# A change to a kernel

A Trainium2 kernel in raw Bass. Each change is traced through the code before it is run; then its result is given, and at the end why.

## The inputs

From the reference program:

~~~python
kernel_name = 'mk_conv_preact_d4_conv_nchw16_e4bbe3'
~~~

The reference program's inputs, by name, type and shape:

~~~text
x: float32 [16, 16, 256, 256]
L0_conv_weight: float32 [16, 16, 3, 3]
L1_conv_W1: float32 [4, 1, 3, 3]
L1_conv_b1: float32 [4]
L1_conv_Wred: float32 [1, 4, 1, 1]
L1_conv_bred: float32 [1]
L1_conv_Wspan: float32 [9, 1, 1, 1]
L1_conv_bspan: float32 [9]
L1_conv_W2: float32 [16, 64, 3, 3]
L1_conv_b2: float32 [16]
L1_conv_Weca: float32 [3]
L2_conv_w: float32 [16]
L2_conv_b: float32 [1]
~~~

## The kernel

This version passes the check below. Parts that the changes do not touch are left out, as marked.

~~~python
from contextlib import ExitStack
import concourse.bass as bass
from concourse import mybir
IMAGES, CHANNELS, SIDE = 16, 16, 256
FEATURES = 4
BLOCK = 8
BLOCKS = SIDE // BLOCK
HALF = BLOCKS // 2
STEPS = HALF // 2
PAD = SIDE + 2
PIXELS = SIDE * SIDE
PAIRS = BLOCKS // 2
P = 128
GROUPS = 4
ROW_N = CHANNELS * PAD
ROW_F = FEATURES * CHANNELS * PAD
ROWS_S = SIDE + 2
MISH_TOP = 20.0
XSLOTS = 3
def build(nc, x, consts, n_scr, f_scr, s_scr, out):
    f32 = mybir.dt.float32
    ALU = mybir.AluOpType
    ACT = mybir.ActivationFunctionType
    AX = mybir.AxisListType
    ctx = ExitStack()
    with ctx:
        def sb(name, shape):
            return ctx.enter_context(nc.sbuf_tensor(name, shape, f32))
        def sem(name):
            return ctx.enter_context(nc.semaphore(name))
# ... lines 31 to 34 left out
        gt = sb("gt", [P, 2, ROW_N])
        halo = [t[0:96, 0:HALF * SIDE].rearrange("p (b w) -> p b w", w=SIDE) for t in (near, gt[:, 0, :])]
        e_one = [e_tile[:, :, :]]
        e_two = [e_tile[:, :, :], gt[:, 0, 0:9 * PAD].rearrange("p (t w) -> p t w", w=PAD)]
# ... lines 39 to 44 left out
        ct = sb("ct", [P, 512])
# ... lines 46 to 60 left out
        bnx, bn1, bn3 = (sb(n, [P, PAIRS, 6]) for n in ("bnx", "bn1", "bn3"))
        mvh, gsh, tvh = sb("mvh", [P, 2]), sb("gsh", [P, 4]), sb("tvh", [P, 4])
        mvt, gst, tvt = sb("mvt", [P, 2]), sb("gst", [P, 4]), sb("tvt", [P, 4])
        rs = [sb(f"rs{k}", [P, 2]) for k in range(4)]
        nb0 = sb("nb0", [P, 1])
        sv_new, sv_mid, sv = sb("sv_new", [P, 4]), sb("sv_mid", [P, 4]), sb("sv", [P, 4])
        msum = sb("msum", [P, PAIRS])
        gsum = sb("gsum", [P, PAIRS])
# ... lines 69 to 88 left out
        gm3 = sb("gm3", [P, 4])
        psum = ctx.enter_context(nc.psum_tensor("psum", [P, 8, 512], f32))
# ... lines 91 to 96 left out
        x_stats, x1_stats, x3_stats = sem("x_stats"), sem("x1_stats"), sem("x3_stats")
        stat_ready, group_ready, var_ready, rstd_ready = (
            [sem(f"{n}_{k}") for k in range(4)] for n in ("stat_ready", "group_ready", "var_ready", "rstd_ready"))
        w0_ready, bias0_ready = sem("w0_ready"), sem("bias0_ready")
        l0_summed, l0_used = sem("l0_summed"), sem("l0_used")
        n_coef, n_made = sem("n_coef"), sem("n_made")
        n_stored = [sem("n_stored_even"), sem("n_stored_odd")]
        SIDES = ("top", "bottom")
# ... lines 105 to 110 left out
        f_stored = [[sem(f"f_{s}_stored_{p}") for p in range(2)] for s in SIDES]
# ... lines 112 to 114 left out
        ti_stored = [sem("ti_even_stored"), sem("ti_odd_stored")]
        e_loaded = [sem("e_even_loaded"), sem("e_odd_loaded")]
        c_summed, c_clamped, c_step, c_gate, c_used = sem("c_summed"), sem("c_clamped"), sem("c_step"), sem("c_gate"), sem("c_used")
        pool_ready, logit_ready, gexp_ready = sem("pool_ready"), sem("logit_ready"), sem("gexp_ready")
        wl_ready, bias2_ready = sem("wl_ready"), sem("bias2_ready")
        z_summed, z_used = sem("z_summed"), sem("z_used")
        ext_ready, ext_turned, ext_wide, lim_ready = sem("ext_ready"), sem("ext_turned"), sem("ext_wide"), sem("lim_ready")
        coef2_ready, y_summed, y_used, y_added = sem("coef2_ready"), sem("y_summed"), sem("y_used"), sem("y_added")
        x2_made, leaky_made = sem("x2_made"), sem("leaky_made")
        acc_added = sem("acc_added")
        swap_summed, coef3_ready, out_stored = sem("swap_summed"), sem("coef3_ready"), sem("out_stored")
        out_made = [sem("out_top_made"), sem("out_bottom_made")]
        passed = {name: sem(name + "_passed") for name in ("sync", "gpsimd", "tensor", "vector")}
        CREDITS = ((l0_used, 2), (z_used, 4), (y_used, 2), (y_added, 4), (c_used, 1), (c_summed, 1), (f_summed[0], 1),
                   (f_summed[1], 1), (f_made[0], 1), (f_made[1], 1), (q_made, 1), (q_summed, 3), (ab_summed, 4), (ti_made, 1),
                   (f_stored[0][0], 16), (f_stored[0][1], 16), (f_stored[1][0], 16), (f_stored[1][1], 16),
                   (ti_stored[0], 16), (ti_stored[1], 16), (out_stored, 16), (coef3_ready, 1))
        CHAIN = (7, 27)
        MADE = 5
        def hold(eng, name, on, value):
            eng.wait_ge(on, value)
            eng.sem_inc(passed[name], 1)
        def rounds(phase_a, phase_b, eng):
            phase_b(None, 0)
            phase_a(0, None, 1)
            phase_b(None, 1)
            with eng.Fori(1, IMAGES - 1) as r:
                phase_a(r, r - 1, r + 1)
                phase_b(r - 1, r + 1)
            phase_a(IMAGES - 1, IMAGES - 2, None)
            phase_b(IMAGES - 2, None)
            phase_a(None, IMAGES - 1, None)
            phase_b(IMAGES - 1, None)
        def steps(step, i, eng):
            if i is None:
                with eng.Fori(0, STEPS) as h:
                    for u in range(2):
                        step(h, u, False, False)
                return
            for u in range(2):
                step(0, u, True, False)
            with eng.Fori(1, STEPS) as h:
                for u in range(2):
                    step(h, u, False, False)
            for u in range(2):
                step(STEPS, u, False, True)
        def behind(i, h, u, first, last):
            if i is None:
                return h, u
            if (first and u == 0) or (last and u == 1):
                return None
            return (h, 0) if u else (h - 1, 1)
        def blocks(img, b, n):
            return xt[:, bass.ds((img % XSLOTS) * BLOCKS + b, n), 1:SIDE + 1]
        block = ctx.enter_context(nc.Block())
        @block.sync
        def _(sp):
# ... lines 172 to 175 left out
            for dst, src in loads:
                sp.dma_start(dst, src).then_inc(consts_in, 16)
            def load_x(n, h, u):
                if not (isinstance(n, int) and n == 0 and h == 0):
                    hold(sp, "sync", x_loaded[u], (n * STEPS + h) * 32)
                for k in range(2):
                    b = h * 4 + (2 * u + k)
                    src = x[bass.ds(n, 1), :, bass.ds(b * BLOCK, BLOCK), :]
                    sp.dma_start(xt[:, bass.ds((n % XSLOTS) * BLOCKS + b, 1), 1:SIDE + 1].rearrange("p b w -> p (b w)"),
                                 bass.AP(src.tensor, src.offset, [[SIDE, BLOCK], [PIXELS, CHANNELS], [1, SIDE]])
                                 ).then_inc(x_loaded[u], 16)
            def load_halo(n, half):
                b0 = (n % XSLOTS) * BLOCKS + half * HALF
                wrap = (n % XSLOTS) * BLOCKS + (1 - half) * (BLOCKS - 1)
                for dx in range(3):
# ... lines 191 to 196 left out
                    for at, b, rows, src, n_blocks in parts:
                        sp.dma_start(halo[half][at:at + 16, b:b + n_blocks, :],
                                     rows[:, bass.ds(src, n_blocks), cols]).then_inc(halo_loaded[half], 16)
            def store_top(i, h, u):
                hold(sp, "sync", f_made[0], i * HALF + h * 2 + u + 2)
                rows = f_scr[bass.ds((h * 2 + u) * BLOCK + 1, BLOCK), :]
                sp.dma_start(rows.rearrange("r (f p c) -> p (r f) c", f=FEATURES, p=4),
                             ft[:, 2 * u, :, :].rearrange("p g w -> p (g w)")).then_inc(f_stored[0][u], 16)
            def store_bottom(i, h, u):
                hold(sp, "sync", f_made[1], i * HALF + h * 2 + u + 2)
                rows = s_scr[bass.ds((i % 2) * ROWS_S + (h * 2 + u + HALF) * BLOCK + 1, BLOCK), :]
                rows = rows.rearrange("r (f w) -> (r f) w", f=FEATURES)
                sp.dma_start(rows[:, 15 * PAD:16 * PAD], ft[0:32, 2 * u + 1, 0, :]).then_inc(f_stored[1][u], 16)
                sp.dma_start(rows[:, 0:3 * PAD], ft[0:32, 2 * u + 1, 1:4, :].rearrange("p g w -> p (g w)")).then_inc(f_stored[1][u], 16)
                sp.dma_start(rows[:, 3 * PAD:15 * PAD].rearrange("r (p c) -> p r c", p=3),
                             ft[32:128, 2 * u + 1, :, :].rearrange("p g w -> p (g w)")).then_inc(f_stored[1][u], 16)
            def store_ti(i, h, u):
                hold(sp, "sync", ti_made, (i * HALF + h * 2 + u + 1) * 2 + 1)
                rows = s_scr[bass.ds((i % 2) * ROWS_S + (h * 2 + u) * BLOCK + 1, BLOCK), :]
                sp.dma_start(rows.rearrange("r (f p c) -> p (r f) c", f=FEATURES, p=4),
                             ti[:, u, :, :].rearrange("p g w -> p (g w)")).then_inc(ti_stored[u], 16)
            def load_e(c, h, u, buffers):
                hold(sp, "sync", c_summed, c * PAIRS + h * 2 + u + 2 - len(buffers))
                src = s_scr[bass.ds((c % 2) * ROWS_S + (h * 2 + u) * 2 * BLOCK, 18), :].rearrange("(m r) (c w) -> (r c) m w", r=2, w=PAD)
                sp.dma_start(buffers[u % len(buffers)], src).then_inc(e_loaded[u], 16)
            def shuffled_stored(c):
                for u in range(2):
                    hold(sp, "sync", f_stored[1][u], (c + 1) * STEPS * 48 + 16)
                    hold(sp, "sync", ti_stored[u], (c + 1) * STEPS * 16 + 16)
            def phase_a(i, c, n):
                if i is None:
                    shuffled_stored(c)
                def step(h, u, first, last):
                    if i is None:
                        load_e(c, h, u, e_two)
                        return
                    if not last:
                        store_top(i, h, u)
                        if n is not None:
                            if first and u == 0 and not isinstance(n, int):
                                hold(sp, "sync", out_stored, (n - 2) * 128 + 16)
                            load_x(n, h, u)
                        if c is not None and not (first and u == 0):
                            load_e(c, h, u, e_one)
                        store_bottom(i, h, u)
                    if last and u == 0 and n is not None:
                        hold(sp, "sync", x_wrapped, (n + 1) * 2)
                        hold(sp, "sync", f_summed[1], (i + 1) * HALF + 1)
                        if c is not None:
                            hold(sp, "sync", c_summed, (c + 1) * PAIRS + 1)
                        load_halo(n, 0)
                        hold(sp, "sync", ab_summed, (i * HALF + HALF - 1) * 2 + 4)
                        load_halo(n, 1)
                    if not first:
                        store_ti(i, h - 1, u)
                steps(step, i, sp)
            def phase_b(t, n):
                if n is not None:
                    for k in range(4):
                        hold(sp, "sync", n_made, n * 6 + (2, 4, 5, 6)[k])
                        sp.dma_start(n_scr[8 * BLOCK * k + 1:8 * BLOCK * (k + 1) + 1, :]
                                     .rearrange("(b r) (c w) -> (r c) b w", r=BLOCK, c=CHANNELS),
                                     n_stage[:, k % 2, 0:8, :]).then_inc(n_stored[k % 2], 16)
                if n is not None and not (isinstance(n, int) and n == 0):
                    shuffled_stored(n - 1)
                    load_e(n - 1, 0, 0, e_one)
                if t is not None:
                    for half in range(2):
                        hold(sp, "sync", out_made[half], (t + 1) * HALF)
                    for r in range(BLOCK):
                        sp.dma_start(out[bass.ds(t, 1), :, r:SIDE:BLOCK, :].rearrange("a c b w -> (a c) b w"),
                                     xt[16 * r:16 * r + 16, bass.ds((t % XSLOTS) * BLOCKS, BLOCKS), 1:SIDE + 1]).then_inc(out_stored, 16)
            for k in range(PAIRS):
                load_x(0, k // 2, k % 2)
# ... lines 271 to 281 left out
        def _(pool):
# ... lines 283 to 289 left out
            def rstd(img, k, src):
                hold(pool, "gpsimd", var_ready[k], img + 1)
                nc.gpsimd.tensor_tensor(rs[k][:, :], src[:, 2:4], expo[:, :], ALU.pow).then_inc(rstd_ready[k], 1)
            def load_r(i, h, u, half):
                hold(pool, "gpsimd", f_summed[half], i * HALF + h * 2 + u + 1)
                src = n_scr[bass.ds((h * 2 + u + half * HALF) * BLOCK, BLOCK + 2), :]
                pool.dma_start(rt[0:120, half, 0:GROUPS * PAD - 2],
                               bass.AP(src.tensor, src.offset, [[1, 3], [GROUPS * PAD, 40], [1, GROUPS * PAD - 2]])
                               ).then_inc(r_loaded[half], 16)
            def load_g(i, h, u, last):
                hold(pool, "gpsimd", f_stored[0][u], (i * STEPS + h + 1) * 16 + 16)
                if u == 0:
                    hold(pool, "gpsimd", f_stored[0][1], (i * STEPS + h + 1) * 16 + 16)
                elif not last:
                    hold(pool, "gpsimd", f_stored[0][0], (i * STEPS + h + 2) * 16 + 16)
                hold(pool, "gpsimd", ab_summed, (i * HALF + h * 2 + u) * 2 + 2)
                src = f_scr[bass.ds((h * 2 + u) * BLOCK, BLOCK + 2), :]
                pool.dma_start(gt[0:120, u, 0:ROW_N - 2],
                               bass.AP(src.tensor, src.offset, [[1, 3], [ROW_N, 40], [1, ROW_N - 2]])).then_inc(g_loaded[u], 16)
            def phase_a(i, c, n):
                if i is None:
                    prepare(c, n)
                    return
                def step(h, u, first, last):
                    if first and u == 0:
                        hold(pool, "gpsimd", n_stored[0], i * 32 + 16)
                    if first and u == 1:
                        hold(pool, "gpsimd", n_stored[1], (i + 1) * 32)
                    if not last:
                        load_r(i, h, u, 0)
                        if first and u == 0:
                            hold(pool, "gpsimd", n_stored[1], i * 32 + 16)
                            hold(pool, "gpsimd", n_stored[0], (i + 1) * 32)
                        load_r(i, h, u, 1)
                    if not first:
                        load_g(i, h - 1, u, last)
                    if last and u == 1:
                        prepare(c, n)
                steps(step, i, pool)
            def prepare(t, n):
                if n is not None:
                    rstd(n, 0, tvh)
                if t is not None:
                    rstd(t, 2, tvt)
            def phase_b(t, n):
                if t is not None:
                    nc.gpsimd.memset(acc[:, :], 0.0).then_inc(acc_added, 1)
                    with pool.Fori(0, 4) as m:
                        for u in range(4):
# ... lines 339 to 341 left out
                            nc.gpsimd.tensor_tensor(acc[:, :].rearrange("p (b w) -> p b w", w=SIDE), acc[:, :].rearrange("p (b w) -> p b w", w=SIDE),
                                                    blocks(t, 2 * k, 2), ALU.add).then_inc(acc_added, 1)
                if n is not None:
                    rstd(n, 1, tvh)
                if t is not None:
                    rstd(t, 3, tvt)
            prepare(None, 0)
            rounds(phase_a, phase_b, pool)
        @block.tensor
        def _(pe):
            pe.wait_ge(consts_in, 144)
            pe.wait_ge(const_made, MADE)
            def group_stats(img, k, small, mv, mats):
                pe.wait_ge(stat_ready[k], img + 1)
                for m, mat in enumerate(mats):
                    last = nc.tensor.matmul(small[:, 2 * m:2 * m + 2], avg[:, mat, :], mv[:, :], start=True, stop=True)
                last.then_inc(group_ready[k], 1)
            def conv1(i, h, u, half):
                pe.wait_ge(r_loaded[half], (i * HALF + h * 2 + u + 1) * 16)
                pe.wait_ge(f_made[half], i * HALF + h * 2 + u + 1)
                for g in range(2):
                    rhs = rt[0:121, half, :].rearrange("p (c w) -> p c w", w=PAD)[:, 2 * g:2 * g + 2, 0:SIDE]
                    last = nc.tensor.matmul(psum[:, 2 * half + g, :], w1[0:121, :], rhs, start=True, stop=True)
                last.then_inc(f_summed[half], 1)
            def reduce(i, h, u, g):
                pe.wait_ge(f_made[1], i * HALF + h * 2 + u + 2)
                pe.wait_ge(q_made, (i * HALF + h * 2 + u) * 2 + g + 1)
                nc.tensor.matmul(psum[:, 4, :], wq[:, :], ft[:, 2 * u + 1, 2 * g:2 * g + 2, 1:SIDE + 1],
                                 start=True, stop=True).then_inc(q_summed, 1)
            def spans(i, h, u, g):
                pe.wait_ge(g_loaded[u], (i * STEPS + h + 1) * 16)
                pe.wait_ge(ti_made, (i * HALF + h * 2 + u) * 2 + g + 1)
                for k in range(2):
                    for pl in range(4):
                        rhs = gt[0:120, u, :].rearrange("p (c w) -> p c w", w=PAD)[:, 4 * pl + 2 * g:4 * pl + 2 * g + 2, 0:SIDE]
                        last = nc.tensor.matmul(psum[32 * pl:32 * pl + 32, 5 + k, :], wab[0:120, k, :], rhs, start=True, stop=True)
                last.then_inc(ab_summed, 1)
            def conv2(c, h, u, buffers):
                pe.wait_ge(e_loaded[u], (c * STEPS + h + 1) * 16)
                pe.wait_ge(c_used, c * PAIRS + h * 2 + u + 1)
                for k in range(6):
                    for s in range(4):
                        rhs = buffers[u % len(buffers)][:, s + k // 3:s + k // 3 + 5:4, k % 3:k % 3 + SIDE]
                        last = nc.tensor.matmul(psum[32 * s:32 * s + 32, 7, :], w2[:, k, :], rhs, start=(k == 0), stop=(k == 5))
                last.then_inc(c_summed, 1)
            def head_groups(n):
                if n is not None:
                    group_stats(n, 0, small_h, mvh, (0, 1))
            def head_bias(n):
                if n is not None:
                    pe.wait_ge(w0_ready, (n + 1) * 4)
                    for k in range(3):
                        nc.tensor.matmul(small_h[:, 8:9], w0s[:, k, :], gsh[:, 0:1], start=(k == 0), stop=False)
                    nc.tensor.matmul(small_h[:, 8:9], w0s[0:96, 3, :], gsh[0:96, 2:3], start=False, stop=True).then_inc(bias0_ready, 1)
            def tail_logit(t):
                if t is not None:
                    pe.wait_ge(pool_ready, t + 1)
                    nc.tensor.matmul(small_t[:, 0:1], avg[:, 4, :], pooled[:, 0:1], start=True, stop=True).then_inc(logit_ready, 1)
            def tail_groups(t):
                if t is not None:
                    group_stats(t, 2, small_t, mvt, (0,))
            def tail_bias(t):
                if t is not None:
                    pe.wait_ge(wl_ready, (t + 1) * 2)
                    nc.tensor.matmul(small_t[:, 4:5], wl[:, :], ab[:, 1:2], start=True, stop=True).then_inc(bias2_ready, 1)
            def phase_a(i, c, n):
                def step(h, u, first, last):
                    lag = behind(i, h, u, first, last)
                    if i is not None:
                        if not last:
                            conv1(i, h, u, 0)
                            conv1(i, h, u, 1)
                        if lag:
                            reduce(i, *lag, 0)
                    if c is not None and lag:
                        if first:
                            pe.wait_ge(coef3_ready, c + 1)
                        conv2(c, *lag, e_two if i is None else e_one)
                    if last and u == 0:
                        head_groups(n)
                    if i is not None:
                        if not first:
                            spans(i, h - 1, u, 0)
                        if last and u == 1:
                            tail_logit(c)
                        if lag:
                            reduce(i, *lag, 1)
                        if not first:
                            spans(i, h - 1, u, 1)
                    if last and u == 0:
                        head_bias(n)
                    if last and u == 1:
                        tail_groups(c)
                if i is None:
                    hold(pe, "tensor", coef3_ready, c + 1)
                steps(step, i, pe)
                if i is None:
                    tail_logit(c)
                    tail_groups(c)
            def phase_b(t, n):
                if n is not None:
                    hold(pe, "tensor", chain[0], n * CHAIN[0] + 4)
                    hold(pe, "tensor", halo_loaded[0], (n + 1) * 144)
                def layer0(n, half, q, u):
                    pe.wait_ge(l0_used, n * PAIRS + 8 * half + q + 1)
                    for k in range(3):
                        rhs = xt[:, bass.ds((n % XSLOTS) * BLOCKS + half * HALF + 2 * q, 2), k:k + SIDE]
                        nc.tensor.matmul(psum[:, u, :], w0s[:, k, :], rhs, start=(k == 0), stop=False)
                    nc.tensor.matmul(psum[:, u, :], w0s[0:96, 3, :], halo[half][:, bass.ds(2 * q, 2), :],
                                     start=False, stop=True).then_inc(l0_summed, 1)
                def layer2(t, half, m, u):
                    for v in range(2):
                        k = m * 4 + (2 * u + v)
                        if half == 0:
                            pe.wait_ge(z_used, (t * PAIRS + k) * 2 + 2)
                        else:
                            pe.wait_ge(y_used, t * PAIRS + k + 1)
                        nc.tensor.matmul(psum[:, 2 + v, :], wls[:, :], blocks(t, 2 * k, 2),
                                         start=True, stop=True).then_inc((z_summed, y_summed)[half], 1)
# ... lines 461 to 502 left out
        def _(act):
# ... lines 504 to 506 left out
            def mish_gate(buf, wait_on, wait_at, done, step_sem, at, total=None):
                act.wait_ge(wait_on, wait_at)
                nc.scalar.activation(buf, buf, ACT.Exp).then_inc(step_sem, 1)
                act.wait_ge(step_sem, at + 1)
                nc.scalar.activation(buf, buf, ACT.Square, bias=1.0).then_inc(step_sem, 1)
                act.wait_ge(step_sem, at + 2)
                nc.scalar.activation(buf, buf, ACT.Ln, bias=0.5, scale=0.5).then_inc(step_sem, 1)
                act.wait_ge(step_sem, at + 3)
                nc.scalar.activation(buf, buf, ACT.Exp, scale=-1.0, accum_out=total).then_inc(done, 1)
            def features(i, h, u, half):
                mish_gate(mt[:, half, :], f_clamped[half], i * HALF + h * 2 + u + 1, f_gate[half], f_step,
                          (i * HALF + h * 2 + u) * 6 + 3 * half)
            def reduced(i, h, u, g, old):
                act.wait_ge(q_summed, (i * HALF + h * 2 + u) * 2 + g + 4)
                if old:
                    act.wait_ge(ti_made, (i * HALF + h * 2 + u - 1) * 2 + 1)
                nc.scalar.activation(qt[:, u, g * 512:(g + 1) * 512], psum[:, 4, :], ACT.Relu,
                                     bias=bcol[:, 0:1]).then_inc(q_made, 1)
            def wrap(n):
                for u in range(2):
                    act.wait_ge(x_loaded[u], (n + 1) * STEPS * 32)
                b = bass.ds((n % XSLOTS) * BLOCKS, BLOCKS)
                nc.scalar.activation(xt[:, b, 0:1], xt[:, b, SIDE:SIDE + 1], ACT.Copy).then_inc(x_wrapped, 1)
                nc.scalar.activation(xt[:, b, SIDE + 1:SIDE + 2], xt[:, b, 1:2], ACT.Copy).then_inc(x_wrapped, 1)
            def prepare(t, n):
                if t is not None:
                    act.wait_ge(logit_ready, t + 1)
                    nc.scalar.activation(gexp[:, :], small_t[:, 0:1], ACT.Exp, scale=1.0 / PIXELS).then_inc(gexp_ready, 1)
            def phase_a(i, c, n):
                def step(h, u, first, last):
                    if last and u == 0 and n is not None:
                        wrap(n)
                    lag = behind(i, h, u, first, last)
                    if i is not None and not last:
                        features(i, h, u, 0)
                    if i is not None and lag:
                        reduced(i, *lag, 0, not first)
                    if i is not None and not last:
                        features(i, h, u, 1)
                    if c is not None and lag:
                        at, tile = lag
                        mish_gate(ct[:, :], c_clamped, c * PAIRS + at * 2 + tile + 1, c_gate, c_step,
                                  (c * PAIRS + at * 2 + tile) * 3, total=gsum[:, bass.ds(at * 2 + tile, 1)])
                    if i is not None and lag:
                        reduced(i, *lag, 1, not first)
                    if last and u == 0:
                        prepare(c, n)
                steps(step, i, act)
                if i is None:
                    prepare(c, n)
# ... lines 557 to 586 left out
        def _(dve):
            V = nc.vector
# ... lines 589 to 593 left out
            HEAD, TAIL = 0, 1
            def link(side, img, ins):
                linked[side] += 1
                ins.then_inc(chain[side], 1)
                hold(dve, "vector", chain[side], img * CHAIN[side] + linked[side])
            def second_moment(k, src, dst):
                V.tensor_copy(dst[:, 0:1], src[:, 0:1])
                V.scalar_tensor_tensor(out=dst[:, 1:2], in0=src[:, 0:1], scalar=src[:, 0:1], in1=src[:, 1:2],
                                       op0=ALU.mult, op1=ALU.add).then_inc(stat_ready[k], 1)
            def aggregate(side, img, done, bn, dst):
                hold(dve, "vector", done, (img + 1) * PAIRS)
                link(side, img, V.bn_aggr(dst, bn[:, :, :].rearrange("p a b -> p (a b)")))
            def group_rstd(side, img, k, sets):
                small, gs, tv = ((small_h, gsh, tvh), (small_t, gst, tvt))[side]
                dve.wait_ge(group_ready[k], img + 1)
                link(side, img, V.tensor_copy(gs[:, 0:2 * sets], small[:, 0:2 * sets]))
                for s in range(sets):
                    last = V.scalar_tensor_tensor(out=tv[:, s:s + 1], in0=gs[:, 2 * s:2 * s + 1], scalar=gs[:, 2 * s:2 * s + 1],
                                                  in1=gs[:, 2 * s + 1:2 * s + 2], op0=ALU.mult, op1=ALU.subtract)
                link(side, img, last)
                V.tensor_scalar(tv[:, 2:2 + sets], tv[:, 0:sets], -1.0, 1e-5, ALU.mult, ALU.add).then_inc(var_ready[k], 1)
                dve.wait_ge(rstd_ready[k], img + 1)
            def clamp(i, h, u, half):
                dve.wait_ge(f_summed[half], i * HALF + h * 2 + u + 2)
                V.tensor_scalar(mt[:, half, :], psum[:, 2 * half:2 * half + 2, :].rearrange("p a b -> p (a b)"),
                                MISH_TOP, None, ALU.min).then_inc(f_clamped[half], 1)
            def features(i, h, u, half):
                dve.wait_ge(f_gate[half], i * HALF + h * 2 + u + 1)
                dve.wait_ge(f_stored[half][u], (i * STEPS + h) * (16, 48)[half] + 16)
                if half:
                    dve.wait_ge(q_summed, (i * HALF + h * 2 + u) * 2 + 1)
                for g in range(2):
                    last = V.scalar_tensor_tensor(
                        out=ft[:, 2 * u + half, 2 * g:2 * g + 2, 1:SIDE + 1],
                        in0=mt[:, half, 512 * g:512 * g + 512].rearrange("p (c w) -> p c w", w=SIDE), scalar=1.0,
                        in1=psum[:, 2 * half + g, :].rearrange("p (c w) -> p c w", w=SIDE),
                        op0=ALU.subtract, op1=ALU.mult, reverse0=True)
                last.then_inc(f_made[half], 1)
            def inverted(i, h, u, g):
                if g == 0:
                    dve.wait_ge(q_made, (i * HALF + h * 2 + u + 1) * 2 + 1)
                    dve.wait_ge(ti_stored[u], (i * STEPS + h) * 16 + 16)
                dve.wait_ge(ab_summed, (i * HALF + h * 2 + u) * 2 + g + 5)
                dst = ti[:, u, 2 * g:2 * g + 2, 1:SIDE + 1]
                V.tensor_tensor(dst, psum[:, 5, :].rearrange("p (c w) -> p c w", w=SIDE),
                                qt[:, u, 512 * g:512 * g + 512].rearrange("p (c w) -> p c w", w=SIDE),
                                ALU.mult).then_inc(ab_mult, 1)
                dve.wait_ge(ab_mult, (i * HALF + h * 2 + u) * 2 + g + 1)
                V.tensor_tensor(dst, psum[:, 6, :].rearrange("p (c w) -> p c w", w=SIDE), dst, ALU.add).then_inc(ti_made, 1)
            def head_moments(n):
                linked[HEAD] = 0
                if n is not None:
                    aggregate(HEAD, n, x_stats, bnx, mvh[:, :])
                    V.scalar_tensor_tensor(out=mvh[:, 1:2], in0=mvh[:, 0:1], scalar=mvh[:, 0:1], in1=mvh[:, 1:2],
                                           op0=ALU.mult, op1=ALU.add).then_inc(stat_ready[0], 1)
            def head_weights(n):
                if n is not None:
                    group_rstd(HEAD, n, 0, 2)
                    for k in range(3):
                        V.tensor_scalar(w0s[:, k, :], w0[:, k, :], rs[0][:, 0:1], None, ALU.mult).then_inc(w0_ready, 1)
                    V.tensor_scalar(w0s[:, 3, :], w0[:, 3, :], rs[0][:, 1:2], None, ALU.mult).then_inc(w0_ready, 1)
            def head_bias(n):
                if n is not None:
                    dve.wait_ge(bias0_ready, n + 1)
                    link(HEAD, n, V.tensor_scalar(nb0[:, :], small_h[:, 8:9], -1.0, None, ALU.mult))
            def tail_pool(t, n):
                linked[TAIL] = 0
                if t is not None:
                    link(TAIL, t, V.tensor_copy(sv[:, :], sv_mid[:, :]))
                if t is None or n is not None or not (isinstance(t, int) and t == IMAGES - 1):
                    V.tensor_copy(sv_mid[:, :], sv_new[:, :])
                if t is not None:
                    dve.wait_ge(c_used, (t + 1) * PAIRS + 1)
                    link(TAIL, t, V.reduce_sum(pooled[:, 0:1], msum[:, :], AX.X))
                    link(TAIL, t, V.reduce_sum(pooled[:, 1:2], gsum[:, :], AX.X))
                    link(TAIL, t, V.tensor_scalar(pooled[:, 1:2], pooled[:, 1:2], -float(PIXELS // BLOCK), bcol[:, 2:3], ALU.add, ALU.mult))
                    V.tensor_scalar(pooled[:, 0:1], pooled[:, 0:1], pooled[:, 1:2], None, ALU.add).then_inc(pool_ready, 1)
            def tail_gate(t):
                if t is not None:
                    dve.wait_ge(gexp_ready, t + 1)
                    link(TAIL, t, V.tensor_scalar(gate[:, :], gexp[:, :], 1.0, None, ALU.add))
                    link(TAIL, t, V.reciprocal(gate[:, :], gate[:, :]))
                    V.tensor_scalar(ad[:, 0:1], gate[:, :], sv[:, 2:3], 1.0, ALU.mult, ALU.add)
                    link(TAIL, t, V.tensor_scalar(ad[:, 1:2], gate[:, :], sv[:, 3:4], None, ALU.mult))
                    V.tensor_scalar(mvt[:, 0:1], sv[:, 0:1], ad[:, 0:1], ad[:, 1:2], ALU.mult, ALU.add)
                    link(TAIL, t, V.tensor_scalar(mvt[:, 1:2], sv[:, 1:2], ad[:, 0:1], ad[:, 0:1], ALU.mult, ALU.mult))
                    V.scalar_tensor_tensor(out=mvt[:, 1:2], in0=mvt[:, 0:1], scalar=mvt[:, 0:1], in1=mvt[:, 1:2],
                                           op0=ALU.mult, op1=ALU.add).then_inc(stat_ready[2], 1)
            def tail_weights(t):
                if t is not None:
                    group_rstd(TAIL, t, 2, 1)
                    link(TAIL, t, V.tensor_scalar(ab[:, 0:1], rs[2][:, 0:1], ad[:, 0:1], None, ALU.mult))
                    V.tensor_scalar(ab[:, 1:2], ad[:, 1:2], gst[:, 0:1], rs[2][:, 0:1], ALU.subtract, ALU.mult).then_inc(wl_ready, 1)
                    V.tensor_scalar(wls[:, :], wl[:, :], ab[:, 0:1], None, ALU.mult).then_inc(wl_ready, 1)
                    dve.wait_ge(bias2_ready, t + 1)
                    link(TAIL, t, V.tensor_scalar(nb2[:, :], small_t[:, 4:5], bcol[:, 1:2], None, ALU.add))
            def phase_a(i, c, n):
                def step(h, u, first, last):
                    lag = behind(i, h, u, first, last)
                    if i is not None and not last:
                        clamp(i, h, u, 0)
                        clamp(i, h, u, 1)
                    if n is not None and not first:
                        pairs = () if last and u else (u, 1) if last else (u,)
                        for p in pairs:
                            dve.wait_ge(x_loaded[p], (n * STEPS + h) * 32)
                            k = (h - 1) * 2 + p
                            V.bn_stats(bnx[:, bass.ds(k, 1), :], blocks(n, 2 * k, 2)).then_inc(x_stats, 1)
                    if last and u == 0:
                        head_moments(n)
                    if last and u == 1:
                        tail_pool(c, n)
                    if i is not None and not last:
                        features(i, h, u, 0)
                    if c is not None and lag:
                        at, tile = lag
                        dve.wait_ge(c_summed, c * PAIRS + at * 2 + tile + 2)
                        V.tensor_scalar(ct[:, :], psum[:, 7, :], bcol[:, 2:3], MISH_TOP, ALU.add, ALU.min).then_inc(c_clamped, 1)
                    if i is not None and not first:
                        inverted(i, h - 1, u, 0)
                    if last and u == 0:
                        head_weights(n)
                    if last and u == 1:
                        tail_gate(c)
                    if i is not None and not last:
                        features(i, h, u, 1)
                    if c is not None and lag:
                        dve.wait_ge(c_gate, c * PAIRS + at * 2 + tile + 1)
                        V.scalar_tensor_tensor(out=ct[:, :], in0=ct[:, :], scalar=1.0, in1=psum[:, 7, :],
                                               op0=ALU.subtract, op1=ALU.mult,
                                               accum_out=msum[:, bass.ds(at * 2 + tile, 1)]).then_inc(c_used, 1)
                    if i is not None and not first:
                        inverted(i, h - 1, u, 1)
                    if last and u == 1:
                        head_bias(n)
                        tail_weights(c)
                steps(step, i, dve)
                if i is None:
                    tail_pool(c, n)
                    tail_gate(c)
                    tail_weights(c)
            def phase_b(t, n):
                if n is not None:
                    hold(dve, "vector", halo_loaded[1], (n + 1) * 144)
                for half in range(2):
# ... lines 739 to 772 left out
                    if t is not None and half == 0:
# ... lines 774 to 790 left out
                        V.tensor_scalar(binv[:, :], nb2[:, :], inv[:, :], None, ALU.mult)
                        link(TAIL, t, V.tensor_scalar(cst[:, :], lim[:, 3:4], inv[:, :], -1.0, ALU.mult, ALU.mult))
                        V.tensor_scalar(cst[:, :], cst[:, :], ad[:, 1:2], None, ALU.add).then_inc(coef2_ready, 1)
                if n is not None:
                    aggregate(HEAD, n, x1_stats, bn1, sv_new[:, 0:2])
                    second_moment(1, sv_new, mvh)
                    group_rstd(HEAD, n, 1, 1)
                    V.tensor_copy(sv_new[:, 2:3], rs[1][:, 0:1])
                    V.scalar_tensor_tensor(out=sv_new[:, 3:4], in0=gsh[:, 0:1], scalar=-1.0, in1=rs[1][:, 0:1],
                                           op0=ALU.mult, op1=ALU.mult).then_inc(n_coef, 1)
                if t is not None:
                    aggregate(TAIL, t, x3_stats, bn3, mvt[:, :])
                    V.scalar_tensor_tensor(out=mvt[:, 1:2], in0=mvt[:, 0:1], scalar=mvt[:, 0:1], in1=mvt[:, 1:2],
                                           op0=ALU.mult, op1=ALU.add).then_inc(stat_ready[3], 1)
                    group_rstd(TAIL, t, 3, 1)
                    V.tensor_scalar(gm3[:, 0:1], gst[:, 0:1], -1.0, None, ALU.mult)
                    link(TAIL, t, V.tensor_scalar(gm3[:, 1:2], small_t[:, 2:3], -float(SIDE), None, ALU.mult))
                    V.tensor_scalar(gm3[:, 2:3], gm3[:, 0:1], rs[3][:, 0:1], None, ALU.mult)
                    dve.wait_ge(swap_summed, t + 1)
                    link(TAIL, t, V.tensor_copy(half_sum[:, :], psum[:, 5, 0:SIDE]))
                    link(TAIL, t, V.scalar_tensor_tensor(out=vs[:, :], in0=psum[:, 5, SIDE:2 * SIDE], scalar=gm3[:, 1:2], in1=half_sum[:, :],
                                                         op0=ALU.add, op1=ALU.add))
                    for b in range(BLOCKS):
                        last = V.scalar_tensor_tensor(out=junk[b].rearrange("p (b w) -> p b w", b=1), in0=blocks(t, b, 1), scalar=gm3[:, 0:1],
# ... lines 815 to 818 left out
                    V.tensor_scalar(osc[:, :], dots[:, :], rs[3][:, 0:1], 1.0, ALU.mult, ALU.add)
                    V.tensor_scalar(obi[:, :], dots[:, :], gm3[:, 2:3], None, ALU.mult).then_inc(coef3_ready, 1)
                    hold(dve, "vector", coef3_ready, t + 2)
                    for b in range(HALF):
                        V.tensor_scalar(blocks(t, b, 1), blocks(t, b, 1), osc[:, b:b + 1], obi[:, b:b + 1],
                                        ALU.mult, ALU.add).then_inc(out_made[0], 1)
                assert linked[HEAD] == (0 if n is None else CHAIN[HEAD]), linked
                assert linked[TAIL] == (0 if t is None else CHAIN[TAIL]), linked
# ... lines 827 to 897 left out
def kernel(x, L0_conv_weight, L1_conv_W1, L1_conv_b1, L1_conv_Wred, L1_conv_bred, L1_conv_Wspan, L1_conv_bspan,
# ... lines 899 to 907 left out
    x_ap = nc.dram_tensor("x_dram", [IMAGES, CHANNELS, SIDE, SIDE], f32, kind="ExternalInput").ap()
    consts = {}
    for name, a in _weights(*weights).items():
        arrays[name + "_dram"] = a
        consts[name] = nc.dram_tensor(name + "_dram", a.shape, f32, kind="ExternalInput").ap()
    n_scr = nc.dram_tensor("normalised", [SIDE + 2, ROW_N], f32, kind="Internal").ap()
    f_scr = nc.dram_tensor("top_features", [SIDE // 2 + 2, ROW_F], f32, kind="Internal").ap()
    s_scr = nc.dram_tensor("shuffled", [2 * (SIDE + 2), ROW_F], f32, kind="Internal").ap()
    out = nc.dram_tensor("out_dram", [IMAGES, CHANNELS, SIDE, SIDE], f32, kind="ExternalOutput").ap()
# ... lines 917 to 920 left out
~~~

## The check

Each version is built for the chip and then run in the instruction-level simulator with its race detector on. The run must end, and the outputs must be finite and agree with the reference within bounds. A version can fail by a data race, a semaphore race, a deadlock, NaN or inf, wrong values, a read of memory that it has not written, or a refusal by the build. The simulator fills memory that was never written with NaN and refuses most reads of bytes that still belong to an earlier tile.

## Change 1, to the kernel above

~~~diff
--- before.py
+++ after.py
@@ -121,14 +121,14 @@
         ext_ready, ext_turned, ext_wide, lim_ready = sem("ext_ready"), sem("ext_turned"), sem("ext_wide"), sem("lim_ready")
         coef2_ready, y_summed, y_used, y_added = sem("coef2_ready"), sem("y_summed"), sem("y_used"), sem("y_added")
         x2_made, leaky_made = sem("x2_made"), sem("leaky_made")
-        acc_added = sem("acc_added")
+        acc_added, means_read = sem("acc_added"), sem("means_read")
         swap_summed, coef3_ready, out_stored = sem("swap_summed"), sem("coef3_ready"), sem("out_stored")
         out_made = [sem("out_top_made"), sem("out_bottom_made")]
         passed = {name: sem(name + "_passed") for name in ("sync", "gpsimd", "tensor", "vector")}
         CREDITS = ((l0_used, 2), (z_used, 4), (y_used, 2), (y_added, 4), (c_used, 1), (c_summed, 1), (f_summed[0], 1),
                    (f_summed[1], 1), (f_made[0], 1), (f_made[1], 1), (q_made, 1), (q_summed, 3), (ab_summed, 4), (ti_made, 1),
                    (f_stored[0][0], 16), (f_stored[0][1], 16), (f_stored[1][0], 16), (f_stored[1][1], 16),
-                   (ti_stored[0], 16), (ti_stored[1], 16), (out_stored, 16), (coef3_ready, 1))
+                   (ti_stored[0], 16), (ti_stored[1], 16), (out_stored, 16), (coef3_ready, 1), (means_read, 1))
         CHAIN = (7, 27)
         MADE = 5
         def hold(eng, name, on, value):
@@ -158,9 +158,7 @@
                     step(h, u, False, False)
             for u in range(2):
                 step(STEPS, u, False, True)
-        def behind(i, h, u, first, last):
-            if i is None:
-                return h, u
+        def behind(h, u, first, last):
             if (first and u == 0) or (last and u == 1):
                 return None
             return (h, 0) if u else (h - 1, 1)
@@ -215,29 +213,16 @@
                 rows = s_scr[bass.ds((i % 2) * ROWS_S + (h * 2 + u) * BLOCK + 1, BLOCK), :]
                 sp.dma_start(rows.rearrange("r (f p c) -> p (r f) c", f=FEATURES, p=4),
                              ti[:, u, :, :].rearrange("p g w -> p (g w)")).then_inc(ti_stored[u], 16)
-            def load_e(c, h, u, buffers):
-                hold(sp, "sync", c_summed, c * PAIRS + h * 2 + u + 2 - len(buffers))
-                src = s_scr[bass.ds((c % 2) * ROWS_S + (h * 2 + u) * 2 * BLOCK, 18), :].rearrange("(m r) (c w) -> (r c) m w", r=2, w=PAD)
-                sp.dma_start(buffers[u % len(buffers)], src).then_inc(e_loaded[u], 16)
-            def shuffled_stored(c):
-                for u in range(2):
-                    hold(sp, "sync", f_stored[1][u], (c + 1) * STEPS * 48 + 16)
-                    hold(sp, "sync", ti_stored[u], (c + 1) * STEPS * 16 + 16)
             def phase_a(i, c, n):
                 if i is None:
-                    shuffled_stored(c)
+                    return
                 def step(h, u, first, last):
-                    if i is None:
-                        load_e(c, h, u, e_two)
-                        return
                     if not last:
                         store_top(i, h, u)
                         if n is not None:
                             if first and u == 0 and not isinstance(n, int):
                                 hold(sp, "sync", out_stored, (n - 2) * 128 + 16)
                             load_x(n, h, u)
-                        if c is not None and not (first and u == 0):
-                            load_e(c, h, u, e_one)
                         store_bottom(i, h, u)
                     if last and u == 0 and n is not None:
                         hold(sp, "sync", x_wrapped, (n + 1) * 2)
@@ -257,9 +242,6 @@
                         sp.dma_start(n_scr[8 * BLOCK * k + 1:8 * BLOCK * (k + 1) + 1, :]
                                      .rearrange("(b r) (c w) -> (r c) b w", r=BLOCK, c=CHANNELS),
                                      n_stage[:, k % 2, 0:8, :]).then_inc(n_stored[k % 2], 16)
-                if n is not None and not (isinstance(n, int) and n == 0):
-                    shuffled_stored(n - 1)
-                    load_e(n - 1, 0, 0, e_one)
                 if t is not None:
                     for half in range(2):
                         hold(sp, "sync", out_made[half], (t + 1) * HALF)
@@ -306,11 +288,26 @@
                 src = f_scr[bass.ds((h * 2 + u) * BLOCK, BLOCK + 2), :]
                 pool.dma_start(gt[0:120, u, 0:ROW_N - 2],
                                bass.AP(src.tensor, src.offset, [[1, 3], [ROW_N, 40], [1, ROW_N - 2]])).then_inc(g_loaded[u], 16)
+            def load_e(c, h, u, buffers):
+                hold(pool, "gpsimd", c_summed, c * PAIRS + h * 2 + u + 2 - len(buffers))
+                src = s_scr[bass.ds((c % 2) * ROWS_S + (h * 2 + u) * 2 * BLOCK, 18), :].rearrange("(m r) (c w) -> (r c) m w", r=2, w=PAD)
+                pool.dma_start(buffers[u % len(buffers)], src).then_inc(e_loaded[u], 16)
+            def shuffled_stored(c):
+                for u in range(2):
+                    hold(pool, "gpsimd", f_stored[1][u], (c + 1) * STEPS * 48 + 16)
+                    hold(pool, "gpsimd", ti_stored[u], (c + 1) * STEPS * 16 + 16)
             def phase_a(i, c, n):
                 if i is None:
+                    shuffled_stored(c)
+                    hold(pool, "gpsimd", coef3_ready, c + 1)
+                    with pool.Fori(0, STEPS) as h:
+                        for u in range(2):
+                            load_e(c, h, u, e_two)
                     prepare(c, n)
                     return
                 def step(h, u, first, last):
+                    if c is not None and not last and not (first and u == 0):
+                        load_e(c, h, u, e_one)
                     if first and u == 0:
                         hold(pool, "gpsimd", n_stored[0], i * 32 + 16)
                     if first and u == 1:
@@ -345,6 +342,10 @@
                     rstd(n, 1, tvh)
                 if t is not None:
                     rstd(t, 3, tvt)
+                if n is not None and not (isinstance(n, int) and n == 0):
+                    shuffled_stored(n - 1)
+                    hold(pool, "gpsimd", n_coef, n + 1)
+                    load_e(n - 1, 0, 0, e_one)
             prepare(None, 0)
             rounds(phase_a, phase_b, pool)
         @block.tensor
@@ -406,17 +407,18 @@
                     nc.tensor.matmul(small_t[:, 4:5], wl[:, :], ab[:, 1:2], start=True, stop=True).then_inc(bias2_ready, 1)
             def phase_a(i, c, n):
                 def step(h, u, first, last):
-                    lag = behind(i, h, u, first, last)
+                    lag = behind(h, u, first, last)
+                    if c is not None and first and u == 0:
+                        pe.wait_ge(means_read, c + 1)
+                        conv2(c, h, u, e_one)
                     if i is not None:
                         if not last:
                             conv1(i, h, u, 0)
                             conv1(i, h, u, 1)
                         if lag:
                             reduce(i, *lag, 0)
-                    if c is not None and lag:
-                        if first:
-                            pe.wait_ge(coef3_ready, c + 1)
-                        conv2(c, *lag, e_two if i is None else e_one)
+                    if c is not None and not last and not (first and u == 0):
+                        conv2(c, h, u, e_two if i is None else e_one)
                     if last and u == 0:
                         head_groups(n)
                     if i is not None:
@@ -433,7 +435,7 @@
                     if last and u == 1:
                         tail_groups(c)
                 if i is None:
-                    hold(pe, "tensor", coef3_ready, c + 1)
+                    hold(pe, "tensor", means_read, c + 1)
                 steps(step, i, pe)
                 if i is None:
                     tail_logit(c)
@@ -536,17 +538,16 @@
                 def step(h, u, first, last):
                     if last and u == 0 and n is not None:
                         wrap(n)
-                    lag = behind(i, h, u, first, last)
+                    lag = behind(h, u, first, last)
                     if i is not None and not last:
                         features(i, h, u, 0)
                     if i is not None and lag:
                         reduced(i, *lag, 0, not first)
                     if i is not None and not last:
                         features(i, h, u, 1)
-                    if c is not None and lag:
-                        at, tile = lag
-                        mish_gate(ct[:, :], c_clamped, c * PAIRS + at * 2 + tile + 1, c_gate, c_step,
-                                  (c * PAIRS + at * 2 + tile) * 3, total=gsum[:, bass.ds(at * 2 + tile, 1)])
+                    if c is not None and not last:
+                        mish_gate(ct[:, :], c_clamped, c * PAIRS + h * 2 + u + 1, c_gate, c_step,
+                                  (c * PAIRS + h * 2 + u) * 3, total=gsum[:, bass.ds(h * 2 + u, 1)])
                     if i is not None and lag:
                         reduced(i, *lag, 1, not first)
                     if last and u == 0:
@@ -689,7 +690,6 @@
                     link(TAIL, t, V.tensor_scalar(nb2[:, :], small_t[:, 4:5], bcol[:, 1:2], None, ALU.add))
             def phase_a(i, c, n):
                 def step(h, u, first, last):
-                    lag = behind(i, h, u, first, last)
                     if i is not None and not last:
                         clamp(i, h, u, 0)
                         clamp(i, h, u, 1)
@@ -705,9 +705,8 @@
                         tail_pool(c, n)
                     if i is not None and not last:
                         features(i, h, u, 0)
-                    if c is not None and lag:
-                        at, tile = lag
-                        dve.wait_ge(c_summed, c * PAIRS + at * 2 + tile + 2)
+                    if c is not None and not last:
+                        dve.wait_ge(c_summed, c * PAIRS + h * 2 + u + 2)
                         V.tensor_scalar(ct[:, :], psum[:, 7, :], bcol[:, 2:3], MISH_TOP, ALU.add, ALU.min).then_inc(c_clamped, 1)
                     if i is not None and not first:
                         inverted(i, h - 1, u, 0)
@@ -717,11 +716,11 @@
                         tail_gate(c)
                     if i is not None and not last:
                         features(i, h, u, 1)
-                    if c is not None and lag:
-                        dve.wait_ge(c_gate, c * PAIRS + at * 2 + tile + 1)
+                    if c is not None and not last:
+                        dve.wait_ge(c_gate, c * PAIRS + h * 2 + u + 1)
                         V.scalar_tensor_tensor(out=ct[:, :], in0=ct[:, :], scalar=1.0, in1=psum[:, 7, :],
                                                op0=ALU.subtract, op1=ALU.mult,
-                                               accum_out=msum[:, bass.ds(at * 2 + tile, 1)]).then_inc(c_used, 1)
+                                               accum_out=msum[:, bass.ds(h * 2 + u, 1)]).then_inc(c_used, 1)
                     if i is not None and not first:
                         inverted(i, h - 1, u, 1)
                     if last and u == 1:
@@ -794,18 +793,20 @@
                 if n is not None:
                     aggregate(HEAD, n, x1_stats, bn1, sv_new[:, 0:2])
                     second_moment(1, sv_new, mvh)
+                if t is not None:
+                    aggregate(TAIL, t, x3_stats, bn3, mvt[:, :])
+                    V.scalar_tensor_tensor(out=mvt[:, 1:2], in0=mvt[:, 0:1], scalar=mvt[:, 0:1], in1=mvt[:, 1:2],
+                                           op0=ALU.mult, op1=ALU.add).then_inc(stat_ready[3], 1)
+                if n is not None:
                     group_rstd(HEAD, n, 1, 1)
                     V.tensor_copy(sv_new[:, 2:3], rs[1][:, 0:1])
                     V.scalar_tensor_tensor(out=sv_new[:, 3:4], in0=gsh[:, 0:1], scalar=-1.0, in1=rs[1][:, 0:1],
                                            op0=ALU.mult, op1=ALU.mult).then_inc(n_coef, 1)
                 if t is not None:
-                    aggregate(TAIL, t, x3_stats, bn3, mvt[:, :])
-                    V.scalar_tensor_tensor(out=mvt[:, 1:2], in0=mvt[:, 0:1], scalar=mvt[:, 0:1], in1=mvt[:, 1:2],
-                                           op0=ALU.mult, op1=ALU.add).then_inc(stat_ready[3], 1)
                     group_rstd(TAIL, t, 3, 1)
                     V.tensor_scalar(gm3[:, 0:1], gst[:, 0:1], -1.0, None, ALU.mult)
                     link(TAIL, t, V.tensor_scalar(gm3[:, 1:2], small_t[:, 2:3], -float(SIDE), None, ALU.mult))
-                    V.tensor_scalar(gm3[:, 2:3], gm3[:, 0:1], rs[3][:, 0:1], None, ALU.mult)
+                    V.tensor_scalar(gm3[:, 2:3], gm3[:, 0:1], rs[3][:, 0:1], None, ALU.mult).then_inc(means_read, 1)
                     dve.wait_ge(swap_summed, t + 1)
                     link(TAIL, t, V.tensor_copy(half_sum[:, :], psum[:, 5, 0:SIDE]))
                     link(TAIL, t, V.scalar_tensor_tensor(out=vs[:, :], in0=psum[:, 5, SIDE:2 * SIDE], scalar=gm3[:, 1:2], in1=half_sum[:, :],
~~~

### Trace

1. The diff in order.
   - New semaphore `means_read`, with `(means_read, 1)` in CREDITS.
   - `behind` loses its `i` argument and its early return.
   - Sync loses `load_e`, `shuffled_stored` and their calls.
   - Gpsimd gains both, with holds on `coef3_ready` (last round) and `n_coef` (phase_b).
   - PE runs `conv2` for tile (h,u) in step (h,u). The first tile goes ahead of conv1 behind `means_read`.
   - ACT's ct gate and DVE's ct clamp and product (`ct`, bank 7, `msum`, `gsum`) move from lag to the current tile.
   - DVE phase_b puts the tail aggregate and `stat_ready[3]` ahead of `group_rstd(HEAD, n, 1, 1)`. `gm3[:, 2:3]` now increments `means_read`.

2. Credits of `means_read`. PE waits `means_read >= c + 1`. With credit 1, c=0 passes at once. For c=1, in `phase_a(2, 1, 3)`, one increment is needed, from t=0 in `phase_b(0, 2)`, the preceding phase. In the last round c=15 needs 15 increments, t=0..14, and t=14 belongs to `phase_b(14, None)`. The counts agree, and they match the old `coef3_ready >= c + 1`.

3. What does the earlier release protect? Line group 91–96, which places `small_h` and `small_t`, is left out. If `small_t` is in bank 7, conv2 must follow its last read. The last reads in phase_b are the copy in `group_rstd(TAIL, t, 3, 1)` and `small_t[:, 2:3]` into `gm3[:, 1:2]`. The latter is a `link`, which holds on its chain before the instruction that increments `means_read`. All reads have completed by then. Later DVE reads touch bank 5, which conv2 does not write.

4. Do PE's `group_stats(t, 3)` writes to `small_t` now meet DVE's copy of `small_h`? `stat_ready[3]` is now raised before that copy, and the Trainium skill's page on PSUM makes same-bank access by two engines a collision. In the unchanged last step, PE's `tail_groups(c)` needs only `stat_ready[2]` from `tail_gate`. DVE's `head_bias` later reads `small_h[:, 8:9]`, and no semaphore orders the two. The passing kernel therefore already needs the two in different banks, since the check includes bank conflicts. The new overlap is of the same kind.

5. DVE chain counts. The two sides have separate chains, and the number of `link` calls per side is unchanged: 7 and 27. `mvt` is rewritten after `group_ready[2]` was waited on. `mvh` and `mvt` are distinct. PE's and gpsimd's head-before-tail order still suits DVE, since `stat_ready[3]` merely arrives early. Gpsimd's `rstd(n,1)`, then `rstd(t,3)`, then the hold on `n_coef` waits only for increments DVE makes without needing `load_e`.

6. May `load_e(n - 1, 0, 0, e_one)` overwrite `e_tile` in phase_b? Sync's `load_halo(n, 0)` waits on `c_summed`, so `near` and `e_tile` may share bytes (the allocation is left out). The old load followed `n_made` at `n * 6 + 6`; the new one follows `n_coef >= n + 1`. `n_coef` comes after `aggregate(HEAD, n, x1_stats, ...)`, which holds for all 16 pairs of layer-0 statistics, so the layer-0 reads of `halo[0]` are over. Junk writes come later on DVE, but the old load was equally unordered with them, so junk cannot lie in those bytes.

7. Opposite direction: `load_halo(n, 0)` waits `c_summed >= (c + 1) * PAIRS + 1`. With credit 1 that is every conv2 of c. The last conv2 is now at (STEPS-1, 1), before the last steps, and each conv2 waited for its load.

8. Loads by trip. First: tile (0,0) is loaded in phase_b on `e_loaded[0]`, giving `(c * STEPS + 1) * 16`. Tile (0,1): gpsimd holds `c_summed >= c * 16 + 2`, so one conv2 of c is done and the single buffer is free. Middle (h=4,u=0): it holds `c * 16 + 9`, so tiles 0..7 are done. Last (7,1): `c * 16 + 16`, 15 tiles done. In the `e_two` round it holds `tile` with credit 1, so tile-2, the same buffer, is done. `gt[:, 0]` is free through `ti_stored` of image 15 and the `coef3_ready >= 16` hold, which covers t=14.

9. Deadlock around a middle step s.
   - Gpsimd's `load_e(s)` waits for conv2(s-1), issued by PE in step s-1 after conv1(s-1), whose `load_r` gpsimd issued a step earlier.
   - conv2(s) needs `c_used` for s-1, from DVE's step s-1, before its `inverted(..., 1)`.
   - DVE's ct clamp(s) needs conv2(s), which precedes spans(s-2) on PE; DVE's `inverted` of s-2 follows the clamp.
   - ACT's gate(s) needs that clamp. Its second `reduced` follows, and PE's second `reduce` needs only earlier `q_made` counts and the first span group.
   - `load_g(s-2)` needs stores of steps up to s-1 and spans up to s-4.
   - No edge points forward.

10. Does step 0 close a ring? PE waits for `means_read` and `e_loaded[0]`. DVE reaches `means_read` after `rstd_ready[3]`, which gpsimd gives before its load. `swap_summed` lies in PE's own phase_b, ahead of conv2. Gpsimd's `shuffled_stored(n - 1)` needs stores that sync issued in the earlier phase_a. This is acyclic.

11. DRAM ordering. Reads of `s_scr` half `c % 2` end before conv2 of c. The next writer of that half, image c+2, follows DVE's features, which come after `c_used` of c. Stores of image c+1 to `f_stored[1]` cannot blur gpsimd's threshold, because they need conv1(c+1), whose `load_r` gpsimd issues after that hold.

12. ct, `msum` and `gsum`: DVE waits on `c_gate` before the product and ACT on `c_clamped` before the gate. `tail_pool` waits `(t + 1) * PAIRS + 1` of `c_used`, all 16 tiles. The last round passes `first=False`, so every tile reaches `conv2`; `lag` is only used where `i is not None`.

13. Legality: the moved DMA is float32 to float32, with the same access pattern. Its 128 × 9 runs of 1,032 bytes are about 1,152 per side, and the Trainium skill's DMA page allows plain copies from GpSimd. `e_loaded` keeps one issuer. One more semaphore is a small addition.

14. Forecast: no fault is found. The riskiest new access is the early conv2 into bank 7, closed by `.then_inc(means_read, 1)` after the linked read of `small_t[:, 2:3]`. Next is the phase_b load into `e_tile`, closed by `hold(pool, "gpsimd", n_coef, n + 1)`. The left-out placements leave some doubt; a pass is expected.

Verdict before the run: it passes the check (chance of passing: 82 in 100).

### Result

The version passed the check.

## Why change 1 passed

A near version failed with a data race:

~~~text
RaceCondition: Single-core race (core 0)
WRITE(gt) without proper synchronization with prior op WRITE(gt) that updates e_odd_loaded to 1936, but this WRITE only waited on e_odd_loaded >= 1920. The prior op is SDMA packets on SWDGE queue 0 (qPoolDynamic) engines 0,1,2,3,4,5,6,7,8,9,10,11,12,13,14,15 (#1009 on engine 0).
[cut]
~~~

From that version to this one:

~~~diff
--- before.py
+++ after.py
@@ -300,4 +300,5 @@
                 if i is None:
                     shuffled_stored(c)
+                    hold(pool, "gpsimd", coef3_ready, c + 1)
                     with pool.Fori(0, STEPS) as h:
                         for u in range(2):
~~~

The place most easily broken is the last round, `phase_a(None, 15, None)`, whose `load_e` uses `e_two` and so writes `gt[:, 0, ...]`. Before the change, sync issued that load after `phase_b(14, None)`, where it held on `out_made[half]` up to (14 + 1) * 16 = 240. DVE makes `out_made[0]` only after `hold(dve, "vector", coef3_ready, t + 2)`, that is 16. So the old load followed all DVE work before `coef3_ready` of image 14.

Gpsimd has no such hold. The added `hold(pool, "gpsimd", coef3_ready, c + 1)` restores the order: 16, with one credit, means images 0 to 14.

The near version differs in that line alone. Its message fits: 15 * 8 * 16 = 1920, and 1936 is the first odd load of image 15, into `gt`. The other `gt` write had seen only image 14's loads. The message does not name its instruction. It is likely a DVE write to `junk[b]` for image 14, which precedes `coef3_ready`; the definition of `junk` is left out.

The rule comes from the message and the code: a DMA load issued by one engine and another engine's write to the same bytes need a semaphore order. Moving a load to another queue drops the waits that queue had already passed.

The trace in hindsight. The forecast was right. Step 8 decided it: it names `gt[:, 0]`, the `coef3_ready >= 16` hold and t=14, and its counts stand when recounted. It does not say which writes before `coef3_ready` the hold orders, nor that the old order came through `out_made`, and step 14 ranks bank 7 and `e_tile` as riskier.

Steps 3, 4, 6 and 10 rested on left-out lines: the places of `small_h`, `small_t`, `near` and `junk`, and PE's `swap_summed`. The passing run settles for the checker the doubts about bank 7, the early `e_tile` load and the ring at step 0. It settles none of them for the chip.

To carry over. When a DMA load moves from one issuing engine to another, list every hold the old queue had passed by then, including those in earlier phases and for other transfers, and check that the new queue waits for the same work before it overwrites a shared buffer.
